# Three-bank rotation for the direct convolution, a later load for the second double's shift rows, and reordered start-up waits and sums

A Trainium2 kernel in raw Bass, reviewed for correctness before it was run.

## The reference

~~~python
import numpy as np
import jax
import jax.numpy as jnp
def _softmax(x, axis=-1):
    return jax.nn.softmax(x, axis=axis)
def _gelu(x):
    return jax.nn.gelu(x, approximate=True)
def _silu(x):
    return jax.nn.silu(x)
def _sigmoid(x):
    return jax.nn.sigmoid(x)
def _layernorm(x, axis=-1, eps=1e-05):
    m = jnp.mean(x, axis=axis, keepdims=True)
    v = jnp.var(x, axis=axis, keepdims=True)
    return (x - m) / jnp.sqrt(v + eps)
def _scatter_add(tgt, idx, src, axis=0):
    return tgt.at[idx].add(src)
def _segment_sum(src, seg, n):
    return jax.ops.segment_sum(src, seg, n)
kernel_name = 'mk_adaln_ffn_d1_seqx_r4_aed725'
def setup_inputs(seed: int=0):
    np.random.seed(seed)
    _w = jnp.asarray
    def _rec_inputs():
        import jax
        import jax.numpy as jnp
        _rk = jax.random.key(seed)
        x = -0.000125 + 0.9999 * jax.random.normal(jax.random.fold_in(_rk, 1), (32, 64, 1024), jnp.float32)
        _lenS = 64 - jax.random.randint(jax.random.fold_in(_rk, 7), (32,), 0, max(1, 64 // 4) + 1, jnp.int32)
        _lenS2 = 64 - jax.random.randint(jax.random.fold_in(_rk, 8), (32,), 0, max(1, 64 // 4) + 1, jnp.int32)
        cond_128 = 0.0061147 + 1.02565 * jax.random.normal(jax.random.fold_in(_rk, 11), (32, 128), jnp.float32)
        fside_S_0 = -0.022604 + 0.987366 * jax.random.normal(jax.random.fold_in(_rk, 12), (64,), jnp.float32)
        return (x, cond_128, fside_S_0)
    x, cond_128, fside_S_0 = _rec_inputs()
    def _L0_cond_setup():
        import jax, jax.numpy as jnp
        import numpy as np
        from jax import lax
        N, C_IN, L = (32, 64, 1024)
        C_OUT, K, GROUPS = (64, 9, 4)
        C_DIM, PAD, STRIDE = (128, 4, 1)
        key = jax.random.key(seed)
        k1, k2, k3, k4, k5 = jax.random.split(key, 5)
        x = jax.random.normal(k1, (N, C_IN, L), dtype=jnp.float32)
        c = jax.random.normal(k2, (N, C_DIM), dtype=jnp.float32)
        weight = jax.random.normal(k3, (C_OUT, C_IN // GROUPS, K), dtype=jnp.float32)
        c_weight = jax.random.normal(k4, (C_OUT, C_DIM), dtype=jnp.float32)
        bias = jax.random.normal(k5, (C_OUT,), dtype=jnp.float32)
        return {'x': x, 'c': c, 'weight': weight, 'c_weight': c_weight, 'bias': bias}
    _L0_cond_all = _L0_cond_setup()
    _L0_cond_in = {k: v for k, v in _L0_cond_all.items() if k in ('weight', 'c_weight')}
    del _L0_cond_all
    def _L0_ffn_setup():
        import jax, jax.numpy as jnp
        import numpy as np
        import math
        IN_DIM = 1024
        FEATURES = 1024
        BATCH, SEQ = (8, 512)
        key = jax.random.key(seed)
        kx, kk = jax.random.split(key)
        x = jax.random.normal(kx, (BATCH, SEQ, IN_DIM), dtype=jnp.float32)
        kernel = jax.random.randint(kk, (IN_DIM, FEATURES), 0, 2) > 0
        scale = jnp.asarray(1.0 / math.sqrt(IN_DIM), dtype=jnp.float32)
        return {'x': x, 'kernel': kernel, 'scale': scale}
    _L0_ffn_all = _L0_ffn_setup()
    _L0_ffn_in = {k: v for k, v in _L0_ffn_all.items() if k in ('kernel', 'scale')}
    del _L0_ffn_all
    return {'x': x, 'cond_128': cond_128, 'fside_S_0': fside_S_0, 'L0_cond_weight': _L0_cond_in['weight'], 'L0_cond_c_weight': _L0_cond_in['c_weight'], 'L0_ffn_kernel': _L0_ffn_in['kernel'], 'L0_ffn_scale': _L0_ffn_in['scale']}
def reference(x, cond_128, fside_S_0, L0_cond_weight, L0_cond_c_weight, L0_ffn_kernel, L0_ffn_scale):
    import jax
    import jax.numpy as jnp
    def _L0_cond_ref(x, c, weight, c_weight, bias):
        import jax, jax.numpy as jnp
        import numpy as np
        from jax import lax
        N, C_IN, L = (32, 64, 1024)
        C_OUT, K, GROUPS = (64, 9, 4)
        C_DIM, PAD, STRIDE = (128, 4, 1)
        out = lax.conv_general_dilated(x, weight, window_strides=(STRIDE,), padding=[(PAD, PAD)], dimension_numbers=('NCH', 'OIH', 'NCH'), feature_group_count=GROUPS)
        ctx = jnp.einsum('nd,od->no', c, c_weight)
        out = out + ctx[:, :, None] + bias[None, :, None]
        return out
    def _L0_ffn_ref(x, kernel, scale):
        import jax, jax.numpy as jnp
        import numpy as np
        import math
        IN_DIM = 1024
        FEATURES = 1024
        BATCH, SEQ = (8, 512)
        w = kernel.astype(x.dtype) * 2.0 - 1.0
        return scale * jnp.einsum('bsi,if->bsf', x, w)
    x = x + _L0_ffn_ref(_L0_cond_ref(x, cond_128, L0_cond_weight, L0_cond_c_weight, fside_S_0), L0_ffn_kernel, L0_ffn_scale)
    return x
_drawn_inputs = setup_inputs
def setup_inputs(seed=0):
    import zlib
    import numpy as np
    out = dict(_drawn_inputs(seed))
    spreads = {}
    factors = {}
    for name, (base, spread) in spreads.items():
        noise = np.random.default_rng([zlib.crc32(name.encode()), seed]).standard_normal(out[name].shape)
        drawn = base * np.exp(spread * noise) if base else spread * noise
        out[name] = jnp.asarray(drawn.astype(out[name].dtype))
    for name, factor in factors.items():
        out[name] = (out[name] * factor).astype(out[name].dtype)
    return out
~~~

## The kernel before

This version passed the check below.

~~~python
import concourse.bass as bass
from concourse import mybir
from contextlib import ExitStack
F32 = mybir.dt.float32
F32R = mybir.dt.float32r
ALU = mybir.AluOpType
ACT = mybir.ActivationFunctionType
P = 128
N, C, L = 32, 64, 1024
TAPS, PAD, GROUPS = 9, 4, 4
CG = C // GROUPS
B = P // CG
M = L // B
K = M // 2
PITCH = 136
BLK_PITCH = 136
PAIRS = N * C // P
DOUBLES = PAIRS // 2
SLOTS = 12
NG = 2 * GROUPS
KH = B // 2
D = 128
BANK = 512
FH = L // BANK
PIECE = BANK // 2
WARM = 14, 2
T = 2 * B
FIRST_BLOCKS = {("ACT", 0): (2, 3), ("SP", 0): (0, 1), ("POOL", 1): (4, 5), ("SP", 1): (6,), ("ACT", 1): (7,)}
FIRST_ORDER = (2, 0, 3, 1), (4, 6, 5, 7)
EARLY = 8
Q_SPLIT = 5
PLAIN = (("A12", "B21", "A"), ("A12", "B22", "B"), ("A22", "B21", "C"), ("A22", "B22", "E"), ("A11", "B11", "A"),
         ("A11", "B12", "B"), ("A21", "B11", "C"), ("A21", "B12", "E"))
CONV_AFTER = {4: 0, 6: 1}
PLAIN_SUMS = {"A": (0, 0), "B": (0, 1), "C": (1, 0), "E": (1, 1)}
PLAIN_BANK = {"P2": "B", "P1": "A", "P5": "C"}
PLAIN_DONE = {"A": 5, "B": 6, "C": 7, "E": 8}
OPERANDS = "A11", "A12", "S1", "S2", "S3", "S4", "A22"
SPLITS = {"A": ("A11", "A12"), "S12": ("S1", "S2"), "S34": ("S3", "S4"), "A22": ("A22",)}
SPLIT_OF = {k: of for of, ks in SPLITS.items() for k in ks}
PRODUCTS = "P1", "P2", "P3", "P4", "P5", "P6", "P7"
OPERAND_OF = {"P1": "A11", "P2": "A12", "P3": "S4", "P4": "A22", "P5": "S1", "P6": "S2", "P7": "S3"}
PRODUCT_OF = {operand: name for name, operand in OPERAND_OF.items()}
SIGNS_OF = {"P1": "B11", "P2": "B21", "P3": "B22", "P4": "T4", "P5": "T1", "P6": "T2", "P7": "T3"}
SUMS = {"C11_P2": (0, 0, "B"), "C11_P1": (0, 0, "A"), "C12_A": (0, 1, "A"), "C22_C": (1, 1, "C"),
        "C22_A": (1, 1, "A"), "C12_C": (0, 1, "C"), "C21_A": (1, 0, "A")}
PRODUCT_READ = {"C11_P2": "P2", "C11_P1": "P1", "C12_A": "P6", "C22_C": "P5", "C22_A": "P7", "C12_C": "P3",
                "C21_A": "P4"}
def conv_product_kernel(nc, x, cond, bias, weight, c_weight, w_bool, scale, shift_dram, out):
    x_pairs = x.rearrange("(j a) c l -> j (a c) l", a=2)
    out_pairs = out.rearrange("(j a) c l -> j (a c) l", a=2)
    ctx = ExitStack()
    with ctx:
        def sb(name, shape, dt=F32):
            return ctx.enter_context(nc.sbuf_tensor(name, shape, dt))
        def ps(name, shape):
            return ctx.enter_context(nc.psum_tensor(name, shape, F32))
        def sem(name):
            return ctx.enter_context(nc.semaphore(name))
        x_phase = [sb(f"x_phase{s}", [P, B, PITCH]) for s in range(2)]
        x_blk = [sb(f"x_blk{s}", [P, NG, BLK_PITCH]) for s in range(2)]
        y_two = [sb(f"y_two{r}", [P, 2, B, C]) for r in range(2)]
        y_sum = [sb(f"y_sum{r}", [P, 2, B, C]) for r in range(2)]
        sums = sb("sums", [P, 4, KH, 2, C])
        s_sum = {k: sums[:, n] for n, k in enumerate(("S1", "S2", "S3", "S4"))}
        hi_all = sb("hi", [P, len(OPERANDS), KH, P], F32R)
        lo_all = sb("lo", [P, len(OPERANDS), KH, P], F32R)
        hi = {k: hi_all[:, n] for n, k in enumerate(OPERANDS)}
        lo = {k: lo_all[:, n] for n, k in enumerate(OPERANDS)}
        hi["A21"], lo["A21"] = hi["S4"], lo["S4"]
        x_nat = sb("x_nat", [P, SLOTS, PAD + L + PAD])
        ident = sb("ident", [C, C])
        w_bytes = sb("w_bytes", [P, B, L], mybir.dt.uint8)
        signs = {k: sb(f"sign_{k}", [P, KH, BANK], F32R) for k in ("B11", "B21", "B22", "T1", "T2", "T3", "T4")}
        signs["B12"] = signs["T4"]
        set_0 = sb("set_0", [P, 3 * K * NG])
        set_1 = w_bytes[:, :, :].rearrange("p u f -> p (u f)").bitcast(F32)[:, 0:3 * K * NG]
        dif = [of[:, 0:2 * K * NG].rearrange("p (e b k) -> p e b k", e=2, b=NG) for of in (set_0[:, :], set_1)]
        odd = [of[:, 2 * K * NG:3 * K * NG].rearrange("p (b k) -> p b k", b=NG) for of in (set_0[:, :], set_1)]
        taps_nat = sb("taps_nat", [C, CG, TAPS])
        taps_exp = sums[0:C].rearrange("o k u a c -> o (k u a c)").rearrange("o (t c q) -> o t c q", t=T, c=CG)
        toeplitz = sb("toeplitz", [P, 3, GROUPS, B, CG])
        warm = sb("warm", [P, BANK], mybir.dt.bfloat16)
        cond_nat = sb("cond_nat", [N, D])
        cw_nat = sb("cw_nat", [C, D])
        cond_t = sb("cond_t", [D, N])
        cw_t = sb("cw_t", [D, C])
        bias_rows = sb("bias_rows", [N, C])
        ones = sb("ones", [N, P])
        early_rows = sb("early_rows", [N, EARLY, C])
        act_warm = sb("act_warm", [C, 1])
        shift_rows = sb("shift_rows", [N, C])
        shift_0 = sb("shift_0", [P, EARLY, C])
        shift = sb("shift", [P, PAIRS, C])
        scale_col = sb("scale_col", [P, 1])
        scale2_col = sb("scale2_col", [P, 1])
        ps_conv = ps("ps_conv", [P, 3, GROUPS, B, CG])
        bank = {k: ps(f"ps_{k}", [P, BANK])[:, :] for k in ("A", "B", "C")}
        ps_toep = ps("ps_toep", [P, 2, B, C])
        ps_last = ps_toep.rearrange("r s u o -> r s (u o)")
        bank["E"] = ps_last[:, 0]
        ps_small = ps_conv[:, 2].rearrange("d g u o -> d (g u o)")
        ps_cond = ps_small[:, 0:N]
        ps_cw = ps_small[:, N:N + C]
        ps_ctx = bank["B"][0:N, 0:C]
        ps_early = bank["C"][:, 0:EARLY * C]
        taps_in, small_in, bias_in, scale_in, shift_in, warm_ok = map(
            sem, ("taps_in", "small_in", "bias_in", "scale_in", "shift_in", "warm_ok"))
        table_ok, ones_ok, rows_ok = sem("table_ok"), sem("ones_ok"), sem("rows_ok")
        w_in = [sem(f"w_in{half}") for half in range(2)]
        x_first = [sem(f"x_first{j}") for j in range(4)]
        x_in = [sem(f"x_in{s}") for s in range(2)]
        blk_first = [[sem(f"blk_first{r}_{a}") for a in range(NG)] for r in range(2)]
        blk_in = [[sem(f"blk_in{s}_{h}") for h in range(2)] for s in range(2)]
        blk_early = sem("blk_early")
        y_in = [sem(f"y_in{s}") for s in range(2)]
        ident_zero, ident_ok, taps_zero, pads_ok, scale_ok, early_done, early_ok = map(
            sem, ("ident_zero", "ident_ok", "taps_zero", "pads_ok", "scale_ok", "early_done", "early_ok"))
        exp_ok, toep_done, toep_ok, small_done, small_ok, ctx_done, shift_ok, shift_out = map(
            sem, ("exp_ok", "toep_done", "toep_ok", "small_done", "small_ok", "ctx_done", "shift_ok", "shift_out"))
        both_ok = sem("both_ok")
        sign_ok = {k: sem(f"sign_ok_{k}") for k in signs}
        conv_done = [sem(f"conv_done{r}") for r in range(2)]
        y_ok = sem("y_ok")
        hi_0 = {k: sem(f"hi_0_{k}") for k in ("A11", "A12", "A21", "A22")}
        lo_0 = {k: sem(f"lo_0_{k}") for k in hi_0}
        plain_done, plain_summed = sem("plain_done"), {k: sem(f"plain_summed_{k}") for k in PLAIN_SUMS}
        phase_ok = [sem(f"phase_ok{r}") for r in range(2)]
        dif_ok = [sem(f"dif_ok{r}") for r in range(2)]
        odd_ok = [sem(f"odd_ok{r}") for r in range(2)]
        m_done = [sem(f"m{n + 1}_done") for n in range(3)]
        mid_ok, y_even_ok, y_odd_ok = map(sem, ("mid_ok", "y_even_ok", "y_odd_ok"))
        s_ok = {k: sem(f"ok_{k}") for k in s_sum}
        hi_ok = {k: sem(f"hi_ok_{k}") for k in SPLITS}
        lo_ok = {k: sem(f"lo_ok_{k}") for k in SPLITS}
        done = {k: sem(f"done_{k}") for k in PRODUCTS}
        summed = {k: sem(f"summed_{k}") for k in SUMS}
        tail_done, tail_ok = sem("tail_done"), sem("tail_ok")
        stored = [sem(f"stored{j}") for j in range(PAIRS)]
        block = ctx.enter_context(nc.Block())
        def runs(d, ahead):
            return d + ahead // 2 < DOUBLES
        def last(d):
            return d == DOUBLES - 1
        def order(d, r):
            return 2 * (d - 2) + r
        def line(d, r, lo_, hi_):
            return x_nat[:, (2 * d + r) % SLOTS, lo_:hi_]
        def row(ap, d, r):
            return ap[2 * d + r]
        def columns(f):
            return PAD + f * BANK, PAD + (f + 1) * BANK
        def wait_blocks(eng, d, r, h):
            if d == 0:
                for a in FIRST_ORDER[h]:
                    eng.wait_ge(blk_first[r][a], 16)
            elif (d, r, h) == (1, 0, 1):
                eng.wait_ge(blk_early, 16 * GROUPS)
            else:
                eng.wait_ge(blk_in[r][h], 16 * GROUPS * (d - 1 if (r, h) == (0, 1) else d))
        def to_block(eng, r, a, landed):
            i, g = a // GROUPS, a % GROUPS
            eng.dma_start(x_blk[r][:, 2 * g + i, 0:M + 1], x_phase[r][a * CG:(a + 1) * CG, :, 0:M + 1]
                          ).then_inc(landed, 16)
        def first_blocks(eng, of, r):
            eng.wait_ge(phase_ok[r], B)
            for h in range(2):
                for a in FIRST_BLOCKS.get((of, h), ()):
                    to_block(eng, r, a, blk_first[r][a])
        def first_phases(copy, q):
            return copy(x_phase[0][:, q, 0:M + 1], x_nat[:, 0, :].rearrange("r (m q) -> r q m", q=B)[:, q])
        def expand_taps(copy, lo_, hi_):
            flat_taps = sums[0:C].rearrange("o k u a c -> o (k u a c)")
            start = flat_taps[:, B - 1 + lo_ * (P - 1):]
            skewed = bass.AP(start.tensor, start.offset, [start.ap[0], [P - 1, hi_ - lo_], [P, TAPS], [B, CG]])
            return copy(skewed, taps_nat[:, :, :].rearrange("o c k -> o k c").unsqueeze(1)
                        .to_broadcast([C, hi_ - lo_, TAPS, CG]))
        def toeplitz_of(copy, s):
            return copy(toeplitz[:, s].rearrange("r g u o -> r u g o"),
                        ps_toep[:, s].rearrange("r u (g o) -> r u g o", g=GROUPS))
        def signs_in(eng, half):
            rows = slice(half * KH, (half + 1) * KH)
            eng.dma_start(w_bytes[:, rows, :], w_bool.rearrange("(m p) f -> m p f", p=B)[:, rows, :]).then_inc(w_in[half], 16)
        def operand(k):
            if k in s_sum:
                return s_sum[k]
            half = slice(0, KH) if k in ("A11", "A21") else slice(KH, B)
            return y_sum[int(k[1]) - 1][:, :, half, :].rearrange("m i u c -> m u i c")
        def group(k):
            if k == "A":
                return y_sum[0][:, :, :, :].rearrange("m i u c -> m u i c")
            if k in ("S12", "S34"):
                n = 0 if k == "S12" else 2
                return sums[:, n:n + 2].rearrange("m n u i c -> m (n u i c)")
            return operand(k)
        def parts(of, k):
            n = OPERANDS.index(SPLITS[k][0])
            both = of[:, n:n + len(SPLITS[k])]
            if k in ("S12", "S34"):
                return both.rearrange("m n u c -> m (n u c)")
            return both.rearrange("m n u (i c) -> m (n u) i c", i=2)
        def images(ap):
            return ap.rearrange("m u (i c) -> m u i c", i=2)
        @block.sync
        def _(sp):
            def load(d, r, landed):
                if 2 * d + r >= SLOTS:
                    sp.wait_ge(stored[2 * d + r - SLOTS], 16)
                sp.dma_start(line(d, r, PAD, PAD + L), row(x_pairs, d, r)).then_inc(landed, 16)
            def to_blocks(d, r):
                if d < 3:
                    sp.wait_ge(conv_done[r], 2 * d)
                else:
                    sp.wait_ge(dif_ok[r], 2 * (d - 2))
                    sp.wait_ge(odd_ok[r], d - 2)
                sp.wait_ge(phase_ok[r], B * (d + 1))
                for a in range(NG):
                    to_block(sp, r, a, blk_in[r][a // GROUPS])
            def store(d, r):
                if d == 0:
                    for k, (of, f) in PLAIN_SUMS.items():
                        if of == r:
                            sp.wait_ge(plain_summed[k], 1)
                else:
                    for k, (of, f, b) in SUMS.items():
                        if of == r and not (last(d) and k == "C21_A"):
                            sp.wait_ge(summed[k], d)
                sp.dma_start(row(out_pairs, d, r), line(d, r, PAD, PAD + L)).then_inc(stored[2 * d + r], 16)
            def store_last(d):
                for k in ("C22_C", "C22_A"):
                    sp.wait_ge(summed[k], d)
                sp.dma_start(out_pairs[2 * d + 1][:, BANK:L], line(d, 1, *columns(1))).then_inc(stored[2 * d + 1], 16)
                for piece in range(2):
                    sp.wait_ge(tail_ok, piece + 2)
                    c = piece * PIECE
                    sp.dma_start(out_pairs[2 * d + 1][:, c:c + PIECE], line(d, 1, PAD + c, PAD + c + PIECE)
                                 ).then_inc(stored[2 * d + 1], 16)
            def step(d):
                if runs(d, 4):
                    to_blocks(d + 2, 0)
                    load(d + 3, 0, x_in[0]) if runs(d, 6) else None
                    to_blocks(d + 2, 1)
                    load(d + 3, 1, x_in[1]) if runs(d, 6) else None
                store(d, 0)
                if last(d):
                    store_last(d)
                else:
                    store(d, 1)
            load(0, 0, x_first[0])
            load(0, 1, x_first[1])
            signs_in(sp, 0)
            first_blocks(sp, "SP", 0)
            first_blocks(sp, "SP", 1)
            load(1, 0, x_first[2])
            signs_in(sp, 1)
            load(1, 1, x_first[3])
            sp.wait_ge(conv_done[0], 2)
            sp.wait_ge(phase_ok[0], 2 * B)
            for a in range(GROUPS):
                to_block(sp, 0, a, blk_in[0][0])
            load(2, 0, x_in[0])
            to_blocks(1, 1)
            load(2, 1, x_in[1])
            for d in range(DOUBLES):
                step(d)
            for j in range(PAIRS - 1):
                sp.wait_ge(stored[j], 16)
            sp.wait_ge(stored[PAIRS - 1], 16 * 3)
        @block.gpsimd
        def _(pool):
            pool.dma_start(bias_rows[:, :], bias.to_broadcast([N, C])).then_inc(bias_in, 16)
            nc.gpsimd.memset(ident[:, :], 0.0).then_inc(ident_zero, 1)
            pool.wait_ge(ident_zero, 1)
            nc.gpsimd.affine_select(out=ident[:, :], in_=ident[:, :], compare_op=ALU.not_equal, fill=1.0,
                                    base=0, pattern=[[-1, C]], channel_multiplier=1).then_inc(ident_ok, 1)
            nc.gpsimd.memset(ones[:, :], 1.0).then_inc(ones_ok, 1)
            nc.gpsimd.memset(x_nat[:, :, 0:PAD], 0.0).then_inc(pads_ok, 1)
            nc.gpsimd.memset(x_nat[:, :, PAD + L:PAD + L + PAD], 0.0).then_inc(pads_ok, 1)
            pool.dma_start(scale_col[:, :], scale.to_broadcast([P, 1])).then_inc(scale_in, 16)
            first_blocks(pool, "POOL", 0)
            first_blocks(pool, "POOL", 1)
            shift_by_image = shift_dram.rearrange("a (i j o) -> (a i) j o", i=2, j=PAIRS)
            pool.wait_ge(shift_ok, 1)
            pool.dma_start(shift_by_image.rearrange("i j o -> j i o"), shift_rows[:, :]).then_inc(shift_out, 16)
            pool.wait_ge(x_first[2], 16)
            for h in range(2):
                wait_blocks(pool, 0, 0, h)
            nc.gpsimd.tensor_copy(x_phase[0][:, :, 0:M + 1],
                                  x_nat[:, 2, :].rearrange("r (m q) -> r q m", q=B)).then_inc(phase_ok[0], B)
            pool.wait_ge(conv_done[0], 2)
            pool.wait_ge(phase_ok[0], 2 * B)
            for a in range(GROUPS, NG):
                to_block(pool, 0, a, blk_early)
            pool.wait_ge(shift_out, 16)
            for i in range(2):
                pool.dma_start(shift[i * K:(i + 1) * K].rearrange("p j o -> p (j o)"),
                               shift_by_image[i:i + 1].rearrange("i j o -> i (j o)").to_broadcast([K, PAIRS * C])
                               ).then_inc(shift_in, 16)
            def differences(d, r):
                if d > 2:
                    pool.wait_ge(m_done[0], order(d - 1, r) + 1)
                    pool.wait_ge(m_done[2], order(d - 1, r) + 1)
                elif r == 1:
                    for k in ("B11", "B12", "B21", "B22", "T3"):
                        pool.wait_ge(sign_ok[k], KH)
                for h in range(2):
                    wait_blocks(pool, d, r, h)
                if r == 1:
                    pool.wait_ge(s_ok["S4"], d - 1)
                for e in range(2):
                    nc.gpsimd.tensor_tensor(dif[r][:, e], x_blk[r][:, :, e:e + M:2], x_blk[r][:, :, e + 1:e + 1 + M:2][:, :, 0:K],
                                            ALU.subtract).then_inc(dif_ok[r], 1)
            for d in range(2, DOUBLES):
                for r in range(2):
                    differences(d, r)
        @block.scalar
        def _(act):
            act.dma_start(taps_nat[:, :, :], weight).then_inc(taps_in, 16)
            act.dma_start(cond_nat[:, :], cond).then_inc(small_in, 16)
            act.dma_start(cw_nat[:, :], c_weight).then_inc(small_in, 16)
            act.wait_ge(ident_ok, 1)
            nc.scalar.copy(act_warm[:, :], ident[:, 0:1]).then_inc(table_ok, 1)
            act.wait_ge(pads_ok, 2)
            act.wait_ge(x_first[0], 16)
            first_phases(nc.scalar.copy, slice(Q_SPLIT, B)).then_inc(phase_ok[0], B - Q_SPLIT)
            first_blocks(act, "ACT", 0)
            act.wait_ge(toep_done, 1)
            toeplitz_of(nc.scalar.copy, 0).then_inc(toep_ok, 1)
            first_blocks(act, "ACT", 1)
            def sign(k):
                rows = 0 if k[1] == "2" else KH
                f = int(k[2]) - 1
                nc.scalar.activation(signs[k][:, :, :], w_bytes[:, rows:rows + KH, f * BANK:(f + 1) * BANK],
                                     ACT.Copy, bias=-0.5, scale=1.0).then_inc(sign_ok[k], KH)
            def to_phases(d, r):
                if d == 1:
                    act.wait_ge(x_first[2 + r], 16)
                else:
                    act.wait_ge(x_in[r], 16 * (d - 1))
                for h in range(2):
                    wait_blocks(act, d - 1, r, h)
                nc.scalar.copy(x_phase[r][:, :, 0:M + 1],
                               line(d, r, 0, PAD + L + PAD).rearrange("r (m q) -> r q m", q=B)).then_inc(phase_ok[r], B)
            def odd_blocks(d, r):
                if d > 2:
                    act.wait_ge(m_done[1], order(d - 1, r) + 1)
                elif r == 1:
                    for k in ("B11", "B12", "B21", "B22", "T3"):
                        act.wait_ge(sign_ok[k], KH)
                for h in range(2):
                    wait_blocks(act, d, r, h)
                nc.scalar.copy(odd[r], x_blk[r][:, :, 1:1 + M:2]).then_inc(odd_ok[r], 1)
            def to_parity(d, r):
                act.wait_ge(lo_ok["A" if r == 0 else "A22"], d - 1)
                for k in (("S2", "S3", "S4") if r == 0 else ("S1", "S3")):
                    act.wait_ge(s_ok[k], d - 1)
                for p, made in ((0, y_even_ok), (1, y_odd_ok)):
                    act.wait_ge(made, order(d, r) + 1)
                    for i in range(2):
                        act.dma_start(y_sum[r][p::2, i], y_two[r][i * K:(i + 1) * K, p]).then_inc(y_in[r], 16)
            def high_0(k):
                act.wait_ge(y_ok, 3 if k == "A12" else 4 * int(k[1]))
                nc.scalar.copy(images(hi[k]), operand(k)).then_inc(hi_0[k], 1)
            def high_part(k, d):
                if k in ("S12", "S34"):
                    for part in SPLITS[k]:
                        act.wait_ge(s_ok[part], d)
                elif d == 1:
                    act.wait_ge(y_ok, 12 if k == "A" else 16)
                else:
                    act.wait_ge(y_in[0 if k == "A" else 1], 16 * 4 * (d - 1))
                if d > 1:
                    for part in SPLITS[k]:
                        act.wait_ge(done[PRODUCT_OF[part]], d - 1)
                else:
                    act.wait_ge(plain_done, {"A": 6, "S12": 1, "S34": 8, "A22": 4}[k])
                nc.scalar.copy(parts(hi_all, k), group(k)).then_inc(hi_ok[k], 1)
            def step(d):
                high_part("A22", d)
                if runs(d, 2) and d > 1:
                    odd_blocks(d + 1, 0)
                high_part("S34", d)
                if runs(d, 2):
                    odd_blocks(d + 1, 1)
                if runs(d, 4):
                    to_phases(d + 2, 0)
                    to_phases(d + 2, 1)
                if runs(d, 2):
                    to_parity(d + 1, 0)
                    to_parity(d + 1, 1)
                    high_part("A", d + 1)
                    high_part("S12", d + 1)
            def first_double():
                act.wait_ge(w_in[0], 16)
                sign("B21")
                sign("B22")
                high_0("A12")
                high_0("A22")
                high_0("A11")
                act.wait_ge(w_in[1], 16)
                sign("B11")
                to_phases(1, 1)
                sign("B12")
                high_0("A21")
                to_phases(2, 0)
                high_part("A", 1)
                to_phases(2, 1)
                high_part("S12", 1)
                odd_blocks(2, 0)
            first_double()
            for d in range(1, DOUBLES):
                step(d)
        @block.vector
        def _(dve):
            nc.vector.memset(warm[:, :], 0.0).then_inc(warm_ok, 1)
            nc.vector.memset(taps_exp, 0.0).then_inc(taps_zero, 1)
            dve.wait_ge(pads_ok, 2)
            dve.wait_ge(x_first[0], 16)
            first_phases(nc.vector.tensor_copy, slice(0, Q_SPLIT)).then_inc(phase_ok[0], Q_SPLIT)
            dve.wait_ge(taps_zero, 1)
            dve.wait_ge(taps_in, 16)
            for half in range(2):
                expand_taps(nc.vector.tensor_copy, half * B // 2, (half + 1) * B // 2).then_inc(exp_ok, 1)
            dve.wait_ge(x_first[1], 16)
            nc.vector.tensor_copy(x_phase[1][:, :, 0:M + 1],
                                  x_nat[:, 1, :].rearrange("r (m q) -> r q m", q=B)).then_inc(phase_ok[1], B)
            dve.wait_ge(toep_done, 2)
            toeplitz_of(nc.vector.tensor_copy, 1).then_inc(toep_ok, 1)
            dve.wait_ge(small_done, 2)
            nc.vector.tensor_copy(cond_t[:, :], ps_cond).then_inc(small_ok, 1)
            nc.vector.tensor_copy(cw_t[:, :], ps_cw).then_inc(small_ok, 1)
            dve.wait_ge(ctx_done, 1)
            dve.wait_ge(bias_in, 16)
            nc.vector.tensor_tensor(shift_rows[:, :], ps_ctx, bias_rows[:, :], ALU.add).then_inc(shift_ok, 1)
            dve.wait_ge(shift_ok, 1)
            dve.wait_ge(ident_ok, 1)
            nc.vector.tensor_tensor(early_rows[:, :, :], shift_rows[:, :].unsqueeze(1).to_broadcast([N, EARLY, C]),
                                    ident[0:N, 0:EARLY].unsqueeze(2).to_broadcast([N, EARLY, C]), ALU.mult
                                    ).then_inc(rows_ok, 1)
            dve.wait_ge(early_done, 1)
            nc.vector.tensor_copy(shift_0[:, :, :].rearrange("m n o -> m (n o)"), ps_early).then_inc(early_ok, 1)
            def sign_sums(k, left, op, right, u=slice(0, KH)):
                nc.vector.tensor_tensor(signs[k][:, u, :], left, right, op).then_inc(sign_ok[k], u.stop - u.start)
            def plain(k, u=slice(0, KH)):
                return signs[k][:, u, :].bitcast(F32)
            def add_shift(d, r, i):
                dve.wait_ge(conv_done[r], 2 * d + i + 1)
                if i == 0:
                    dve.wait_ge(early_ok, 1)
                if d == 1 and i == 0:
                    for k in (("A11", "A12") if r == 0 else ("A21", "A22")):
                        dve.wait_ge(lo_0[k], 1)
                pieces = [(slice(0, B), 2)]
                if (d, r, i) == (0, 0, 1):
                    pieces = [(slice(KH, B), 1), (slice(0, KH), 1)]
                for u, halves in pieces:
                    nc.vector.tensor_tensor(
                        y_sum[r][:, i, u].rearrange("m u (g o) -> m g u o", g=GROUPS), ps_conv[:, i, :, u],
                        shift_0[:, 4 * d + 2 * r + i].rearrange("m (g o) -> m g o", g=GROUPS).unsqueeze(2)
                        .to_broadcast([P, GROUPS, u.stop - u.start, CG]), ALU.add).then_inc(y_ok, halves)
            def low_0(k):
                dve.wait_ge(hi_0[k], 1)
                nc.vector.tensor_tensor(images(lo[k]), operand(k), images(hi[k]).bitcast(F32), ALU.subtract
                                        ).then_inc(lo_0[k], 1)
            def fast_y(d, r):
                n = order(d, r)
                even, uneven = (y_two[r][:, p].rearrange("m u (g o) -> m g u o", g=GROUPS) for p in range(2))
                dve.wait_ge(m_done[1], n + 1)
                dve.wait_ge(shift_in, 32)
                if d > 2:
                    dve.wait_ge(y_in[r], 16 * 4 * (d - 2))
                nc.vector.tensor_tensor(uneven, ps_conv[:, 1],
                                        shift[:, 2 * d + r].rearrange("m (g o) -> m g o", g=GROUPS).unsqueeze(2)
                                        .to_broadcast([P, GROUPS, B, CG]), ALU.add).then_inc(mid_ok, 1)
                dve.wait_ge(mid_ok, n + 1)
                dve.wait_ge(m_done[0], n + 1)
                nc.vector.tensor_tensor(even, ps_conv[:, 0], uneven, ALU.add).then_inc(y_even_ok, 1)
                dve.wait_ge(m_done[2], n + 1)
                nc.vector.tensor_tensor(uneven, uneven, ps_conv[:, 2], ALU.subtract).then_inc(y_odd_ok, 1)
            def combine(k, d):
                left, op, right = {"S1": ("A21", ALU.add, "A22"), "S2": ("S1", ALU.subtract, "A11"),
                                   "S3": ("A11", ALU.subtract, "A21"), "S4": ("A12", ALU.subtract, "S2")}[k]
                if d == 1:
                    dve.wait_ge(toep_done, 2)
                if k in ("S1", "S3"):
                    if d == 1:
                        dve.wait_ge(y_ok, 16)
                    else:
                        for r in range(2):
                            dve.wait_ge(y_in[r], 16 * 4 * (d - 1))
                if d > 1:
                    dve.wait_ge(lo_ok[SPLIT_OF[k]], d - 1)
                for part in (left, right):
                    if part in s_ok:
                        dve.wait_ge(s_ok[part], d)
                nc.vector.tensor_tensor(operand(k), operand(left), operand(right), op).then_inc(s_ok[k], 1)
            def low_part(k, d):
                dve.wait_ge(hi_ok[k], d)
                if d > 1:
                    for part in SPLITS[k]:
                        dve.wait_ge(done[PRODUCT_OF[part]], d - 1)
                else:
                    dve.wait_ge(plain_done, {"A": 6, "S12": 1, "S34": 8, "A22": 4}[k])
                nc.vector.tensor_tensor(parts(lo_all, k), group(k), parts(hi_all, k).bitcast(F32), ALU.subtract
                                        ).then_inc(lo_ok[k], 1)
            def sum_up(k, d):
                r, f, b = SUMS[k]
                dve.wait_ge(done[PRODUCT_READ[k]], d)
                before = {"C11_P1": "C11_P2", "C22_A": "C22_C", "C12_C": "C12_A"}.get(k)
                if before:
                    dve.wait_ge(summed[before], d)
                there = line(d, r, *columns(f))
                nc.vector.scalar_tensor_tensor(there, bank[b], scale2_col[:, :], there,
                                               ALU.mult, ALU.add).then_inc(summed[k], 1)
            def finish_last(d):
                dve.wait_ge(done["P7"], d)
                there = line(d, 1, *columns(0))
                nc.vector.scalar_tensor_tensor(there, bank["A"], scale2_col[:, :], there,
                                               ALU.mult, ALU.add).then_inc(tail_ok, 1)
                dve.wait_ge(tail_ok, 1)
                for piece in range(2):
                    c = PAD + piece * PIECE
                    dve.wait_ge(tail_done, piece + 1)
                    there = line(d, 1, c, c + PIECE)
                    nc.vector.scalar_tensor_tensor(there, ps_last[:, piece, 0:PIECE], scale2_col[:, :], there,
                                                   ALU.mult, ALU.add).then_inc(tail_ok, 1)
            def plain_sum(b):
                r, f = PLAIN_SUMS[b]
                dve.wait_ge(plain_done, PLAIN_DONE[b])
                there = line(0, r, *columns(f))
                nc.vector.scalar_tensor_tensor(there, bank[b], scale2_col[:, :], there, ALU.mult, ALU.add
                                               ).then_inc(plain_summed[b], 1)
            def first_double():
                LOW, HIGH = slice(0, KH // 2), slice(KH // 2, KH)
                add_shift(0, 0, 0)
                add_shift(0, 0, 1)
                low_0("A12")
                add_shift(0, 1, 0)
                add_shift(0, 1, 1)
                dve.wait_ge(scale_in, 16)
                nc.vector.tensor_scalar(scale2_col[:, :], scale_col[:, :], 2.0, 0.0, ALU.mult, ALU.add
                                        ).then_inc(scale_ok, 1)
                low_0("A22")
                low_0("A11")
                for half in range(2):
                    dve.wait_ge(w_in[half], 16)
                sign_sums("T3", w_bytes[:, 0:KH, BANK:L], ALU.subtract, w_bytes[:, KH:B, BANK:L])
                dve.wait_ge(toep_ok, 2)
                nc.vector.tensor_tensor(toeplitz[:, 2], toeplitz[:, 0], toeplitz[:, 1], ALU.add).then_inc(both_ok, 1)
                low_0("A21")
                dve.wait_ge(sign_ok["T3"], KH)
                dve.wait_ge(sign_ok["B11"], KH)
                sign_sums("T2", plain("T3"), ALU.add, plain("B11"))
                dve.wait_ge(scale_ok, 1)
                plain_sum("A")
                dve.wait_ge(sign_ok["T2"], KH)
                dve.wait_ge(sign_ok["B22"], KH)
                sign_sums("T1", plain("B22", LOW), ALU.subtract, plain("T2", LOW), LOW)
                add_shift(1, 0, 0)
                sign_sums("T1", plain("B22", HIGH), ALU.subtract, plain("T2", HIGH), HIGH)
                add_shift(1, 0, 1)
                plain_sum("B")
                plain_sum("C")
                low_part("A", 1)
                add_shift(1, 1, 0)
                add_shift(1, 1, 1)
                for k in s_sum:
                    combine(k, 1)
                plain_sum("E")
                low_part("S12", 1)
            def last_signs(u):
                dve.wait_ge(sign_ok["B21"], KH)
                dve.wait_ge(plain_done, len(PLAIN))
                sign_sums("T4", plain("B21", u), ALU.subtract, plain("T2", u), u)
            def step(d):
                if d > 1:
                    sum_up("C21_A", d - 1)
                    combine("S3", d)
                    low_part("S12", d)
                    combine("S4", d)
                sum_up("C11_P2", d)
                sum_up("C11_P1", d)
                if runs(d, 2):
                    fast_y(d + 1, 0)
                low_part("A22", d)
                if runs(d, 2):
                    fast_y(d + 1, 1)
                if d == 1:
                    last_signs(slice(0, KH // 2))
                if last(d):
                    low_part("S34", d)
                    for k in ("C22_C", "C12_A", "C12_C", "C22_A"):
                        sum_up(k, d)
                    finish_last(d)
                else:
                    sum_up("C12_A", d)
                    low_part("S34", d)
                    if d == 1:
                        last_signs(slice(KH // 2, KH))
                    sum_up("C22_C", d)
                    sum_up("C22_A", d)
                    low_part("A", d + 1)
                    combine("S1", d + 1)
                    sum_up("C12_C", d)
                    combine("S2", d + 1)
            first_double()
            for d in range(1, DOUBLES):
                step(d)
        @block.tensor
        def _(pe):
            def keep_busy(count):
                for _ in range(count):
                    nc.tensor.matmul(bank["A"], warm[:, 0:P], warm[:, :], start=True, stop=True)
            pe.wait_ge(warm_ok, 1)
            keep_busy(WARM[0])
            pe.wait_ge(ident_ok, 1)
            pe.wait_ge(exp_ok, 2)
            for s in range(2):
                for u in range(B):
                    now = nc.tensor.transpose(ps_toep[:, s, u], taps_exp[:, B * s + u].rearrange("o c q -> o (c q)"),
                                              ident[:, :])
                now.then_inc(toep_done, 1)
            pe.wait_ge(small_in, 32)
            nc.tensor.transpose(ps_cond, cond_nat[:, :], ident[0:N, 0:N]).then_inc(small_done, 1)
            nc.tensor.transpose(ps_cw, cw_nat[:, :], ident[:, :]).then_inc(small_done, 1)
            keep_busy(WARM[1])
            def contexts():
                pe.wait_ge(small_ok, 2)
                nc.tensor.matmul(ps_ctx, cond_t[:, :], cw_t[:, :], start=True, stop=True).then_inc(ctx_done, 1)
            def early_shift():
                pe.wait_ge(ones_ok, 1)
                pe.wait_ge(rows_ok, 1)
                nc.tensor.matmul(ps_early, ones[:, :], early_rows[:, :, :].rearrange("k n o -> k (n o)"),
                                 start=True, stop=True).then_inc(early_done, 1)
            def conv(d, r):
                for h in range(2):
                    if d > 0:
                        wait_blocks(pe, d, r, h)
                    if r == 1 or d > 0:
                        pe.wait_ge(y_ok, 8 * d + 4 * r + 2 * h - 2)
                    for a in FIRST_ORDER[h]:
                        g = a - h * GROUPS
                        if d == 0:
                            pe.wait_ge(blk_first[r][a], 16)
                        for s in range(2):
                            now = nc.tensor.matmul(ps_conv[:, h, g].rearrange("m u o -> m (u o)"),
                                                   x_blk[r][:, 2 * g + h, s:s + M],
                                                   toeplitz[:, s, g].rearrange("r u o -> r (u o)"),
                                                   start=(s == 0), stop=(s == 1))
                        if (d, r, h, a) == (0, 0, 0, FIRST_ORDER[0][0]):
                            contexts()
                        if (d, r, h, a) == (0, 0, 1, FIRST_ORDER[1][0]):
                            early_shift()
                    now.then_inc(conv_done[r], 1)
            def fast_conv(d, r):
                n = order(d, r)
                if n == 0:
                    pe.wait_ge(y_ok, 16)
                    pe.wait_ge(both_ok, 1)
                for m, taps, read in ((1, 2, mid_ok), (0, 0, y_even_ok), (2, 1, y_odd_ok)):
                    if n:
                        pe.wait_ge(read, n)
                    if m == 1:
                        pe.wait_ge(odd_ok[r], d - 1)
                    else:
                        pe.wait_ge(dif_ok[r], 2 * (d - 2) + (1 if m == 0 else 2))
                    for g in range(GROUPS):
                        both = slice(2 * g, 2 * g + 2)
                        of = odd[r][:, both] if m == 1 else dif[r][:, m // 2, both]
                        now = nc.tensor.matmul(ps_conv[:, m, g].rearrange("m u o -> m (u o)"),
                                               of.rearrange("r b k -> r (b k)"),
                                               toeplitz[:, taps, g].rearrange("r u o -> r (u o)"), start=True, stop=True)
                    now.then_inc(m_done[m], 1)
            def product(k, d, dest, start, stop, free=None, before=0, c=0, signal=None):
                of = OPERAND_OF[k]
                pe.wait_ge(hi_ok[SPLIT_OF[of]], d)
                if free and (before or d > 1):
                    pe.wait_ge(summed[free], d - 1 + before)
                if d == 1 and k in PLAIN_BANK:
                    pe.wait_ge(plain_summed[PLAIN_BANK[k]], 1)
                if d == 1:
                    pe.wait_ge(sign_ok[SIGNS_OF[k]], KH)
                for part in (hi, lo):
                    if part is lo:
                        pe.wait_ge(lo_ok[SPLIT_OF[of]], d)
                    for u in range(KH):
                        now = nc.tensor.matmul(dest, part[of][:, u, :],
                                               signs[SIGNS_OF[k]][:, KH - 1 - u, c:c + dest.shape[-1]],
                                               start=start and u == 0 and part is hi,
                                               stop=stop and u == KH - 1 and part is lo, skip_group_check=True)
                now.then_inc(signal if signal else done[k], 1)
            def first_double():
                for n, (of, k, b) in enumerate(PLAIN):
                    pe.wait_ge(hi_0[of], 1)
                    pe.wait_ge(sign_ok[k], KH)
                    opens = n < 4
                    for part in (hi, lo):
                        if part is lo:
                            pe.wait_ge(lo_0[of], 1)
                        for u in range(KH):
                            now = nc.tensor.matmul(bank[b], part[of][:, u, :], signs[k][:, KH - 1 - u, :],
                                                   start=opens and u == 0 and part is hi,
                                                   stop=not opens and u == KH - 1 and part is lo, skip_group_check=True)
                    now.then_inc(plain_done, 1)
                    if n in CONV_AFTER:
                        conv(1, CONV_AFTER[n])
            def step(d):
                product("P2", d, bank["B"], True, True, "C11_P2")
                product("P1", d, bank["A"], True, False, "C21_A")
                if runs(d, 2):
                    fast_conv(d + 1, 0)
                    fast_conv(d + 1, 1)
                if last(d):
                    product("P5", d, bank["C"], True, False, "C12_C")
                    product("P6", d, bank["A"], False, False, "C11_P1", 1)
                    product("P3", d, bank["C"], False, True, "C22_C", 1)
                    product("P7", d, bank["A"], False, False, "C12_A", 1)
                else:
                    product("P6", d, bank["A"], False, False, "C11_P1", 1)
                    product("P5", d, bank["C"], True, False, "C12_C")
                    product("P7", d, bank["A"], False, False, "C12_A", 1)
                    product("P3", d, bank["C"], False, True, "C22_C", 1)
                if last(d):
                    pe.wait_ge(plain_summed["E"], 1)
                    for piece in range(2):
                        product("P4", d, ps_last[:, piece, 0:PIECE], True, True, None, 0, piece * PIECE, tail_done)
                else:
                    product("P4", d, bank["A"], False, True, "C22_A", 1)
            pe.wait_ge(toep_ok, 2)
            conv(0, 0)
            conv(0, 1)
            first_double()
            for d in range(1, DOUBLES):
                step(d)
    return nc
def kernel(x, cond_128, fside_S_0, L0_cond_weight, L0_cond_c_weight, L0_ffn_kernel, L0_ffn_scale):
    import numpy as np
    import concourse.bacc as bacc
    from concourse.bass_utils import run_bass_kernel_spmd
    nc = bacc.Bacc("TRN2", target_bir_lowering=False, num_devices=1)
    arrays = {
        "x": np.ascontiguousarray(x),
        "cond": np.ascontiguousarray(cond_128),
        "bias": np.ascontiguousarray(fside_S_0).reshape(1, C),
        "weight": np.ascontiguousarray(L0_cond_weight),
        "c_weight": np.ascontiguousarray(L0_cond_c_weight),
        "w_bool": np.ascontiguousarray(L0_ffn_kernel),
        "scale": np.ascontiguousarray(L0_ffn_scale).reshape(1, 1),
    }
    args = [nc.dram_tensor(name, a.shape, mybir.dt.from_np(a.dtype), kind="ExternalInput").ap()
            for name, a in arrays.items()]
    shift_dram = nc.dram_tensor("shift_dram", (1, N * C), F32, kind="Internal").ap()
    out = nc.dram_tensor("out", (N, C, L), F32, kind="ExternalOutput").ap()
    conv_product_kernel(nc, *args, shift_dram, out)
    r = run_bass_kernel_spmd(nc, [arrays], core_ids=[0])
    return r.results[0]["out"]
~~~

## The change

The change shortens the start of the kernel. The direct convolutions of the first two doubles rotate over all three banks of `ps_conv`, so the tensor engine can run one convolution further ahead of the vector engine. Only the first four shift rows come from the early matmul; the next four arrive by broadcast DMA from `shift_dram`. The Toeplitz transposes start on a finer `exp_ok` count, and some sums of the first step move to where the vector engine has slack.

~~~diff
--- before.py
+++ after.py
@@ -26,9 +26,9 @@
 WARM = 14, 2
 T = 2 * B
 FIRST_BLOCKS = {("ACT", 0): (2, 3), ("SP", 0): (0, 1), ("POOL", 1): (4, 5), ("SP", 1): (6,), ("ACT", 1): (7,)}
 FIRST_ORDER = (2, 0, 3, 1), (4, 6, 5, 7)
-EARLY = 8
+EARLY = 4
 Q_SPLIT = 5
 PLAIN = (("A12", "B21", "A"), ("A12", "B22", "B"), ("A22", "B21", "C"), ("A22", "B22", "E"), ("A11", "B11", "A"),
          ("A11", "B12", "B"), ("A21", "B11", "C"), ("A21", "B12", "E"))
 CONV_AFTER = {4: 0, 6: 1}
@@ -69,8 +69,9 @@
         lo = {k: lo_all[:, n] for n, k in enumerate(OPERANDS)}
         hi["A21"], lo["A21"] = hi["S4"], lo["S4"]
         x_nat = sb("x_nat", [P, SLOTS, PAD + L + PAD])
         ident = sb("ident", [C, C])
+        offset = sb("offset", [P, 32])
         w_bytes = sb("w_bytes", [P, B, L], mybir.dt.uint8)
         signs = {k: sb(f"sign_{k}", [P, KH, BANK], F32R) for k in ("B11", "B21", "B22", "T1", "T2", "T3", "T4")}
         signs["B12"] = signs["T4"]
         set_0 = sb("set_0", [P, 3 * K * NG])
@@ -89,9 +90,9 @@
         ones = sb("ones", [N, P])
         early_rows = sb("early_rows", [N, EARLY, C])
         act_warm = sb("act_warm", [C, 1])
         shift_rows = sb("shift_rows", [N, C])
-        shift_0 = sb("shift_0", [P, EARLY, C])
+        shift_0 = sb("shift_0", [P, 2 * EARLY, C])
         shift = sb("shift", [P, PAIRS, C])
         scale_col = sb("scale_col", [P, 1])
         scale2_col = sb("scale2_col", [P, 1])
         ps_conv = ps("ps_conv", [P, 3, GROUPS, B, CG])
@@ -115,8 +116,9 @@
         blk_early = sem("blk_early")
         y_in = [sem(f"y_in{s}") for s in range(2)]
         ident_zero, ident_ok, taps_zero, pads_ok, scale_ok, early_done, early_ok = map(
             sem, ("ident_zero", "ident_ok", "taps_zero", "pads_ok", "scale_ok", "early_done", "early_ok"))
+        next_in = sem("next_in")
         exp_ok, toep_done, toep_ok, small_done, small_ok, ctx_done, shift_ok, shift_out = map(
             sem, ("exp_ok", "toep_done", "toep_ok", "small_done", "small_ok", "ctx_done", "shift_ok", "shift_out"))
         both_ok = sem("both_ok")
         sign_ok = {k: sem(f"sign_ok_{k}") for k in signs}
@@ -149,8 +151,10 @@
         def row(ap, d, r):
             return ap[2 * d + r]
         def columns(f):
             return PAD + f * BANK, PAD + (f + 1) * BANK
+        def part(d, r, i):
+            return ps_conv[:, (4 * d + 2 * r + i) % 3]
         def wait_blocks(eng, d, r, h):
             if d == 0:
                 for a in FIRST_ORDER[h]:
                     eng.wait_ge(blk_first[r][a], 16)
@@ -291,8 +295,11 @@
             pool.wait_ge(phase_ok[0], 2 * B)
             for a in range(GROUPS, NG):
                 to_block(pool, 0, a, blk_early)
             pool.wait_ge(shift_out, 16)
+            for i in range(2):
+                pool.dma_start(shift_0[:, EARLY + i:2 * EARLY:2],
+                               shift_by_image[i:i + 1, 2:4].to_broadcast([P, 2, C])).then_inc(next_in, 16)
             for i in range(2):
                 pool.dma_start(shift[i * K:(i + 1) * K].rearrange("p j o -> p (j o)"),
                                shift_by_image[i:i + 1].rearrange("i j o -> i (j o)").to_broadcast([K, PAIRS * C])
                                ).then_inc(shift_in, 16)
@@ -437,26 +444,28 @@
             nc.vector.tensor_tensor(early_rows[:, :, :], shift_rows[:, :].unsqueeze(1).to_broadcast([N, EARLY, C]),
                                     ident[0:N, 0:EARLY].unsqueeze(2).to_broadcast([N, EARLY, C]), ALU.mult
                                     ).then_inc(rows_ok, 1)
             dve.wait_ge(early_done, 1)
-            nc.vector.tensor_copy(shift_0[:, :, :].rearrange("m n o -> m (n o)"), ps_early).then_inc(early_ok, 1)
+            nc.vector.tensor_copy(shift_0[:, 0:EARLY].rearrange("m n o -> m (n o)"), ps_early).then_inc(early_ok, 1)
             def sign_sums(k, left, op, right, u=slice(0, KH)):
                 nc.vector.tensor_tensor(signs[k][:, u, :], left, right, op).then_inc(sign_ok[k], u.stop - u.start)
             def plain(k, u=slice(0, KH)):
                 return signs[k][:, u, :].bitcast(F32)
             def add_shift(d, r, i):
                 dve.wait_ge(conv_done[r], 2 * d + i + 1)
-                if i == 0:
+                if i == 0 and d == 0:
                     dve.wait_ge(early_ok, 1)
+                elif i == 0:
+                    dve.wait_ge(next_in, 32)
                 if d == 1 and i == 0:
                     for k in (("A11", "A12") if r == 0 else ("A21", "A22")):
                         dve.wait_ge(lo_0[k], 1)
                 pieces = [(slice(0, B), 2)]
                 if (d, r, i) == (0, 0, 1):
                     pieces = [(slice(KH, B), 1), (slice(0, KH), 1)]
                 for u, halves in pieces:
                     nc.vector.tensor_tensor(
-                        y_sum[r][:, i, u].rearrange("m u (g o) -> m g u o", g=GROUPS), ps_conv[:, i, :, u],
+                        y_sum[r][:, i, u].rearrange("m u (g o) -> m g u o", g=GROUPS), part(d, r, i)[:, :, u],
                         shift_0[:, 4 * d + 2 * r + i].rearrange("m (g o) -> m g o", g=GROUPS).unsqueeze(2)
                         .to_broadcast([P, GROUPS, u.stop - u.start, CG]), ALU.add).then_inc(y_ok, halves)
             def low_0(k):
                 dve.wait_ge(hi_0[k], 1)
@@ -565,9 +574,8 @@
                 add_shift(1, 1, 0)
                 add_shift(1, 1, 1)
                 for k in s_sum:
                     combine(k, 1)
-                plain_sum("E")
                 low_part("S12", 1)
             def last_signs(u):
                 dve.wait_ge(sign_ok["B21"], KH)
                 dve.wait_ge(plain_done, len(PLAIN))
@@ -577,12 +585,16 @@
                     sum_up("C21_A", d - 1)
                     combine("S3", d)
                     low_part("S12", d)
                     combine("S4", d)
-                sum_up("C11_P2", d)
-                sum_up("C11_P1", d)
+                if d > 1:
+                    sum_up("C11_P2", d)
+                    sum_up("C11_P1", d)
                 if runs(d, 2):
                     fast_y(d + 1, 0)
+                if d == 1:
+                    sum_up("C11_P2", d)
+                    sum_up("C11_P1", d)
                 low_part("A22", d)
                 if runs(d, 2):
                     fast_y(d + 1, 1)
                 if d == 1:
@@ -594,12 +606,14 @@
                     finish_last(d)
                 else:
                     sum_up("C12_A", d)
                     low_part("S34", d)
+                    sum_up("C22_C", d)
                     if d == 1:
                         last_signs(slice(KH // 2, KH))
-                    sum_up("C22_C", d)
                     sum_up("C22_A", d)
+                    if d == 1:
+                        plain_sum("E")
                     low_part("A", d + 1)
                     combine("S1", d + 1)
                     sum_up("C12_C", d)
                     combine("S2", d + 1)
@@ -613,10 +627,10 @@
                     nc.tensor.matmul(bank["A"], warm[:, 0:P], warm[:, :], start=True, stop=True)
             pe.wait_ge(warm_ok, 1)
             keep_busy(WARM[0])
             pe.wait_ge(ident_ok, 1)
-            pe.wait_ge(exp_ok, 2)
             for s in range(2):
+                pe.wait_ge(exp_ok, s + 1)
                 for u in range(B):
                     now = nc.tensor.transpose(ps_toep[:, s, u], taps_exp[:, B * s + u].rearrange("o c q -> o (c q)"),
                                               ident[:, :])
                 now.then_inc(toep_done, 1)
@@ -635,16 +649,16 @@
             def conv(d, r):
                 for h in range(2):
                     if d > 0:
                         wait_blocks(pe, d, r, h)
-                    if r == 1 or d > 0:
-                        pe.wait_ge(y_ok, 8 * d + 4 * r + 2 * h - 2)
+                    if 4 * d + 2 * r + h > 2:
+                        pe.wait_ge(y_ok, 2 * (4 * d + 2 * r + h - 2))
                     for a in FIRST_ORDER[h]:
                         g = a - h * GROUPS
                         if d == 0:
                             pe.wait_ge(blk_first[r][a], 16)
                         for s in range(2):
-                            now = nc.tensor.matmul(ps_conv[:, h, g].rearrange("m u o -> m (u o)"),
+                            now = nc.tensor.matmul(part(d, r, h)[:, g].rearrange("m u o -> m (u o)"),
                                                    x_blk[r][:, 2 * g + h, s:s + M],
                                                    toeplitz[:, s, g].rearrange("r u o -> r (u o)"),
                                                    start=(s == 0), stop=(s == 1))
                         if (d, r, h, a) == (0, 0, 0, FIRST_ORDER[0][0]):
~~~

## The check

The check is the build for the chip, then a run in the instruction-level simulator with its race detector on. The run must end, and the outputs must be finite and agree with the reference within bounds. The ways it can end:

A. it passes
B. a data race: two accesses to the same memory (SBUF, PSUM or DRAM) that nothing orders, a PSUM bank conflict among them
C. a semaphore race: a wait that different increments can meet, or an increment or clear that is not ordered with a wait and can change what the wait sees
D. deadlock or hang: instructions wait on each other for ever, whether the build finds the cycle, the simulator stops, or the run times out
E. NaN or inf turns up in an output or on the way
F. wrong values: finite, but they differ from the reference by more than the check allows
G. a read of memory that was never written or still holds another tile's data, or an access out of bounds
H. the build refuses the kernel: no space, an operand or instruction that the hardware rules do not allow, or a check of the builder such as low-precision accumulation
I. the chip stops the program with an error

## The review, before the run

**PSUM rotation.** `part(d, r, i)` gives banks 0,1,2,0,1,2,0,1 for n = 0..7. Convolution n must wait for `add_shift` n-3. Each `add_shift` adds 2 to `y_ok`, so the need is 2(n-2), which is what `pe.wait_ge(y_ok, 2 * (4 * d + 2 * r + h - 2))` asks. The split (0,0,1) case adds 1+1, so n=4 waiting for 4 is right.

Bank 2 also holds `ps_cond` and `ps_cw`. The PE passes `small_ok` >= 2 in `contexts()`, inside conv(0,0), before n=2 writes that bank. `fast_conv` still waits for `y_ok` 16. Safe.

**Name lookup.** `part` is also a loop variable in `product`, `combine` and others, but only as a local there. `conv` and `add_shift` see the outer function.

**Shift rows.** `shift_by_image[i, j]` is image 2j+i. Columns j=2,3 go to rows 4+i and 6+i of `shift_0`, which are images 4..7. Two DMAs add 32 to `next_in`, and `add_shift(1, r, 0)` waits for 32. The early copy writes rows 0..3 only, so the regions are disjoint. The pool reaches these DMAs after `conv_done[0]` >= 2 and `shift_out`, and neither needs `add_shift(1, 0, 0)`. No cycle.

**Reordered DVE work.**
- `fast_y(2, 0)` now precedes `C11_P2` and `C11_P1`. PE issues P2 and P1 at d=1 without waiting for those sums, then `fast_conv(2, 0)`, so nothing is circular. P6 waits for `C11_P1` only after `fast_conv(2, 1)`, which of the DVE work in `step(1)` needs only `fast_y(2, 0)`.
- `plain_sum("E")` moves after `C22_A`. Bank E is untouched until the last double, which waits for `plain_summed["E"]`. SP stalls longer in `store(0, 1)`, but the loads and blocks that step 1 needs are issued before it.
- `last_signs` HIGH after `C22_C` still precedes P4's need of `T4`.

**Space.** `offset` costs 128 bytes per partition and `early_rows` gives back 1024. About 205 KiB is used, and one semaphore is added to roughly 137. Safe.

**Toeplitz start, the least trusted place.** The old code waited `exp_ok` 2 before any transpose. Now `pe.wait_ge(exp_ok, s + 1)` lets the s=0 transposes run after the first `expand_taps` only. That is correct only if the first expansion fills all of t = 0..7 in `taps_exp`.

The write addresses are `B - 1 + lo_*(P-1)` plus steps 127 over j, 128 over the tap k and 8 over c. That is 7 + 127j + 128k + 8c = 128(j+k) + 8c + (7-j). So t = j+k and q = 7-j.

The halves split j, not t:
- Half 0 has j = 0..3 and writes t = 0..11.
- Half 1 has j = 4..7 and writes t = 4..15.

The s=0 transposes read all 128 elements of each of t = 0..7. At t=4 the entry j=4, k=0 (q=3) comes from half 1. At t=7 every q of 0..3 does.

After `exp_ok` reaches 1, DVE goes straight into the second expansion. It writes 4·9·16 = 576 elements per partition while PE reads the same bytes for u = 4..7. The waits PE has passed (`warm_ok`, `ident_ok`, `exp_ok` >= 1) say nothing about the second write, and DVE waits for nothing from PE. This is an unordered write and read of the same bytes of `sums`.

The memory was zeroed by the `taps_exp` memset, so an early read gives finite zeros for missing taps. Without a race report the result would be wrong values, not NaN. The s=1 transposes wait for 2 and are fine.

Chances: A 5%, B 84%, C 1%, D 2%, E 1%, F 5%, G 1%, H 1%, I 0%.

Forecast: B.

## The result

The version failed with a data race.

~~~text
RaceCondition: Single-core race (core 0)
READ(sums) without proper synchronization with prior op WRITE(sums) which is DVE instruction #5, but this READ is only synchronized with DVE instructions through #4.
Prior Instruction I-819 : DVE TensorCopy out=[dt.float32@sums_set+515:[[2048, 64], [127, 4], [8, 144]]] in=[dt.float32@taps_nat_set:[[144, 64], [0, 4], [1, 9], [9, 16]]]  update:S[exp_ok]++1
Current Instruction I-1348 :  PE Matmult out=[dt.float32@ps_toep_set+256:[[1024, 128], [1, 64]]] in=[dt.float32@ident_set:[[64, 64], [1, 64]], dt.float32@sums_set+512:[[2048, 64], [1, 128]]] start_tensor_calc=True stop_tensor_calc=True is_transpose=True tile_size=(64, 128) tile_position=(0, 0) 
~~~

## The repair

A later version passed the same check. Against the failing version:

~~~diff
--- before.py
+++ after.py
@@ -628,9 +628,11 @@
             pe.wait_ge(warm_ok, 1)
             keep_busy(WARM[0])
             pe.wait_ge(ident_ok, 1)
+            pe.wait_ge(exp_ok, 1)
             for s in range(2):
-                pe.wait_ge(exp_ok, s + 1)
                 for u in range(B):
+                    if (s, u) == (0, B // 2):
+                        pe.wait_ge(exp_ok, 2)
                     now = nc.tensor.transpose(ps_toep[:, s, u], taps_exp[:, B * s + u].rearrange("o c q -> o (c q)"),
                                               ident[:, :])
                 now.then_inc(toep_done, 1)
~~~

## Why

**The fault.** Two lines meet. The writer, in the vector block, is `expand_taps(nc.vector.tensor_copy, half * B // 2, (half + 1) * B // 2).then_inc(exp_ok, 1)`, run for two halves. The reader, in the tensor block, is the changed wait `pe.wait_ge(exp_ok, s + 1)`, placed once before the eight transposes of each `s`. It treats the first expansion as enough for all eight transposes of `s` = 0. The two loops split different things.

**The arithmetic.** `expand_taps` writes at `B - 1 + lo_ * (P - 1)` with a step of 127 over j, 128 over the tap k and 8 over c. For index j the address is 7 + 127j + 128k + 8c, that is 128(j+k) + 8c + (7-j). Row t of `taps_exp` is therefore j+k.

- The first half has j = 0..3 and touches t = 0..11.
- The second half has j = 4..7 and touches t = 4..15.

The transposes of `s` = 0 read `taps_exp[:, B * s + u]`, so t = 0..7, all 128 elements each. Rows 0 to 3 need only j up to 3, which is the first half. Rows 4 to 7 take entries from both.

**The message.** The write is at `sums_set+515`, and 7 + 4·127 = 515, so it is the second expansion. Its `[8, 144]` is the 9 taps and 16 channels merged, since 128 = 16·8. The read is `sums_set+512` for 128 elements, and 512/128 = 4. Its output, `ps_toep_set+256`, is 4·64. So it is the transpose of `s` = 0, u = 4, the first to read bytes of the second half.

The vector instructions in code order are the memset of `warm`, the memset of `taps_exp`, the phase copy, the first expansion and the second expansion. The write is number 5. The wait for `exp_ok` >= 1 covers the engine through number 4, as the message says. Nothing else that the tensor engine has passed by then orders number 5.

**The repair.** `pe.wait_ge(exp_ok, 1)` before the loop keeps the early start for u = 0..3. The added `if (s, u) == (0, B // 2):` with `pe.wait_ge(exp_ok, 2)` holds u = 4 and all later transposes, those of `s` = 1 included, until the second expansion is done. The second half starts at 515, past the last byte of row 3 at element 511, so the four early transposes share no bytes with it.

This is a cure: every transpose now follows the expansions that write the rows it reads. The removed `s + 1` wait was the fault itself. The repair changes nothing else, and the later version passed. The rotation of `ps_conv`, the DMA into `shift_0` and the moved sums therefore needed no correction for this check.

**Not settled.** No run shows what values the early transposes would have read, nor whether the outputs would have left the bounds. Going back to one `exp_ok` >= 2 wait before the loop should also remove the race, without the overlap (not run with the rest of this change).

## On a chip

It can do harm on a chip: the engines run independently, and the Trainium skill's page "Trainium Architecture — The Big Picture" calls unsynchronised access to the same memory a real hazard. By the code, a transpose that wins the race reads the memset's zeros where taps belong, so the Toeplitz operand would lack taps and the convolution would come out finite but wrong. Whether the tensor engine would win on a chip is not shown.

## The review in hindsight

The review was right in the letter and in the place. The deciding step was "The halves split j, not t", which came from reducing the access pattern to t = j+k instead of trusting that two halves and two values of `s` match.

It then named u = 4..7 as the transposes at risk and t = 4, j = 4 as the first shared row. The message's offsets 515 and 512 agree with both. It also checked that no other wait the tensor engine had passed covered the second expansion.

The parts it closed as safe, namely the bank rotation, the shift rows and the moved sums, stayed unchanged in the version that passed. No real flaw shows in the argument that decided it.

## What to carry to other kernels

When one wait for a whole producer is split into a wait per part, work out which addresses each part writes and which each consumer reads. Equal loop counts do not mean that the parts match, least of all with a skewed access pattern, where a producer's half can spill into most of the rows. On each engine that consumes the data, find the first instruction in its order that touches the second part's bytes and check that the larger wait stands before it, as it does in the passing version at `s` = 0, u = `B // 2`.
